# A change to a kernel

A Trainium2 kernel in Tile. Each change is traced through the code before it is run; then its result is given, and at the end why.

## The inputs

From the reference program:

~~~python
kernel_name = 'mk_xattn_ffn_d2_seqx_r8_df4a0a'
~~~

The reference program's inputs, by name, type and shape:

~~~text
x: float32 [64, 64, 128]
ctx_768: float32 [64, 64, 96]
mask_BxS_bf1: bool [64, 64]
mask_BxS2_bf1: bool [64, 64]
L0_xattn_Wq: float32 [128, 128]
L0_xattn_Wk: float32 [96, 128]
L0_xattn_Wv: float32 [96, 128]
L0_xattn_W_film_in: float32 [128, 256]
L0_xattn_b_film_in: float32 [256]
L0_xattn_W_film_out: float32 [128, 256]
L0_xattn_b_film_out: float32 [256]
L0_xattn_g_norm_in: float32 [128]
L0_xattn_b_norm_in: float32 [128]
L0_xattn_g_norm_out: float32 [128]
L0_xattn_b_norm_out: float32 [128]
L0_xattn_g_ffn: float32 [128]
L0_xattn_b_ffn: float32 [128]
L0_xattn_W1: float32 [128, 512]
L0_xattn_b1: float32 [512]
L0_xattn_W2: float32 [512, 128]
L0_xattn_b2: float32 [128]
L0_xattn_log_dt: float32 [128]
L0_xattn_A_re: float32 [128, 64]
L0_xattn_A_im: float32 [128, 64]
L0_xattn_C_re: float32 [128, 64]
L0_xattn_C_im: float32 [128, 64]
L0_xattn_D_skip: float32 [128]
L0_xattn_mod_gate: float32 []
L0_ffn_rw1: float32 [128, 512]
L0_ffn_rb1: float32 [512]
L0_ffn_rw2: float32 [512, 8]
L0_ffn_rb2: float32 [8]
L0_ffn_ew1: float32 [8, 128, 512]
L0_ffn_eb1: float32 [8, 512]
L0_ffn_ew2: float32 [8, 512, 128]
L0_ffn_eb2: float32 [8, 128]
L1_xattn_Wq: float32 [128, 128]
L1_xattn_bq: float32 [128]
L1_xattn_Wk: float32 [96, 128]
L1_xattn_bk: float32 [128]
L1_xattn_Wv: float32 [96, 128]
L1_xattn_bv: float32 [128]
L1_xattn_Wo: float32 [128, 128]
L1_xattn_bo: float32 [128]
L1_xattn_scale: float32 [1]
L1_ffn_Wg: float32 [8, 128]
L1_ffn_W1: float32 [8, 256, 128]
L1_ffn_b1: float32 [8, 256]
L1_ffn_A1: float32 [8, 16, 128]
L1_ffn_B1: float32 [8, 256, 16]
L1_ffn_W2: float32 [8, 128, 256]
L1_ffn_b2: float32 [8, 128]
L1_ffn_A2: float32 [8, 16, 256]
L1_ffn_B2: float32 [8, 128, 16]
L1_ffn_W3: float32 [8, 256, 128]
L1_ffn_b3: float32 [8, 256]
L1_ffn_A3: float32 [8, 16, 128]
L1_ffn_B3: float32 [8, 256, 16]
~~~

## The kernel

This version passes the check below.

~~~python
import math
from contextlib import ExitStack
import numpy as np
import concourse.bass as bass
import concourse.tile as tile
from concourse import mybir
from concourse._compat import with_exitstack
from concourse.masks import make_identity
F32 = mybir.dt.float32
I32 = mybir.dt.int32
U32 = mybir.dt.uint32
U8 = mybir.dt.uint8
AF = mybir.ActivationFunctionType
ALU = mybir.AluOpType
AX = mybir.AxisListType
PSUM = bass.MemoryType.PSUM
DRAM = bass.MemoryType.DRAM
P = 128
NT = 32
NG = 8
GT = 4
EPS = 1e-5
TAKEN = -3.0e38
MASKED = -1.0e30
E8 = 8
CAP = 512
NSLOT = E8 * CAP
PV = {}
_at = 0
for _n, _w in (
    ("log_dt", 1), ("D_skip", 1), ("g_ffn", 1), ("b_ffn", 1), ("b1", 4), ("rb1", 4),
    ("bq", 1), ("bk", 1), ("bv", 1), ("eb1", 32), ("lb1", 16), ("lb3", 16),
    ("A_re", 64), ("A_im", 64), ("C_re", 64), ("C_im", 64),
):
    PV[_n] = (_at, _w)
    _at += _w
NPV = _at
RV = {}
_at = 0
for _n, _w in (
    ("g_in", 128), ("b_in", 128), ("g_out", 128), ("b_out", 128), ("b2", 128), ("bo", 128),
    ("eb2", 1024), ("bf_in", 256), ("bf_out", 256), ("rb2", 8), ("mod_gate", 1), ("scale", 1),
):
    RV[_n] = (_at, _w)
    _at += _w
NRV = _at
def bc(ap, axis, n):
    a = ap.unsqueeze(axis)
    shape = list(a.shape)
    shape[axis] = n
    return a.to_broadcast(shape)
def pipelined(stages, beside=()):
    todo, live, beside = list(stages), [], list(beside)
    end = object()
    while todo or live:
        if todo:
            live.append(todo.pop(0))
        live = [s for s in live if next(s, end) is not end]
        beside = [s for s in beside if next(s, end) is not end]
    for s in beside:
        for _ in s:
            pass
@with_exitstack
def fused_kernel(ctx: ExitStack, tc: tile.TileContext, d, out):
    nc = tc.nc
    V, A, G, T = nc.vector, nc.scalar, nc.gpsimd, nc.tensor
    cst = ctx.enter_context(tc.tile_pool(name="cst", bufs=1))
    wk = ctx.enter_context(tc.tile_pool(name="wk", bufs=2))
    sm = ctx.enter_context(tc.tile_pool(name="sm", bufs=3))
    pst = ctx.enter_context(tc.tile_pool(name="pst", bufs=2, space=PSUM))
    psm = ctx.enter_context(tc.tile_pool(name="psm", bufs=4, space=PSUM))
    pss = ctx.enter_context(tc.tile_pool(name="pss", bufs=2, space=PSUM))
    dram = ctx.enter_context(tc.tile_pool(name="dram", bufs=1, space=DRAM))
    def pt():
        return pst.tile([P, 512], F32, tag="t", name="pt")
    def pm():
        return psm.tile([P, 512], F32, tag="m", name="pm")
    def ps():
        return pss.tile([P, 512], F32, tag="s", name="ps")
    def w4(tag, **kw):
        return wk.tile([P, GT, P], F32, tag=tag, name=tag, **kw)
    x_v = d["x"].rearrange("(n p) c -> p n c", p=P)
    ctx_v = d["ctx"].rearrange("(n p) c -> p n c", p=P)
    out_v = out.rearrange("(n p) c -> p n c", p=P)
    X = []
    for g in range(NG):
        X.append(cst.tile([P, GT, P], F32, tag=f"X{g}", name=f"X{g}"))
    ctxT = [cst.tile([96, 512], F32, tag=f"ctxT{g}", name=f"ctxT{g}") for g in range(NG)]
    nc.sync.dma_start(X[0], x_v[:, 0:GT, :])
    pv = cst.tile([P, NPV], F32, name="pv")
    nc.sync.dma_start(pv, d["pv"])
    rv = cst.tile([P, NRV], F32, name="rv")
    nc.scalar.dma_start(rv, d["rv"].to_broadcast([P, NRV]))
    def col(name, i=0):
        a, _ = PV[name]
        return pv[:, a + i : a + i + 1]
    def cols(name):
        a, w = PV[name]
        return pv[:, a : a + w]
    def row(name):
        a, w = RV[name]
        return rv[:, a : a + w]
    def load(name, shape, src, eng=nc.sync):
        t = cst.tile(shape, F32, tag=name, name=name)
        eng.dma_start(t, src)
        return t
    Wq0 = load("Wq0", [P, P], d["Wq0"])
    Wk0 = load("Wk0", [96, P], d["Wk0"])
    Wv0 = load("Wv0", [96, P], d["Wv0"])
    WF = load("WF", [P, 512], d["WF"])
    vm8 = cst.tile([P, NT, 64], U8, name="vm8")
    for b2 in range(2):
        nc.scalar.dma_start(
            vm8[64 * b2 : 64 * b2 + 64],
            bc(d["vmask"].rearrange("(n two) g -> two n g", two=2)[b2], 0, 64),
        )
    tm8 = cst.tile([P, NT], U8, name="tm8")
    nc.scalar.dma_start(tm8, d["tmask"])
    W1 = load("W1", [P, 512], d["W1"])
    W2 = load("W2", [P, 4, P], d["W2"].rearrange("(c p) e -> p c e", p=P))
    rw1 = load("rw1", [P, 512], d["rw1"])
    rw2 = load("rw2", [P, 4, E8], d["rw2"].rearrange("p (c e) -> p c e", e=E8))
    Wq1 = load("Wq1", [P, P], d["Wq1"])
    Wk1 = load("Wk1", [96, P], d["Wk1"])
    Wv1 = load("Wv1", [96, P], d["Wv1"])
    Wo1 = load("Wo1", [P, P], d["Wo1"])
    WgT = load("WgT", [P, E8], d["WgT"])
    lb2 = load("lb2", [E8, P], d["lb2"])
    ident = cst.tile([P, P], F32, name="ident")
    make_identity(nc, ident)
    ones = cst.tile([P, P], F32, name="ones")
    G.memset(ones, 1.0)
    mhalf = cst.tile([P, GT], F32, name="mhalf")
    G.memset(mhalf, -0.5)
    tri = cst.tile([P, P], F32, name="tri")
    G.affine_select(
        out=tri, in_=ones, compare_op=ALU.is_gt, fill=0.0, base=0, pattern=[[1, P]], channel_multiplier=-1
    )
    I2 = cst.tile([P, 64], F32, name="I2")
    V.tensor_tensor(I2, ident[:, 0:64], ident[:, 64:128], ALU.add)
    def block_mask(name, width, n):
        m = cst.tile([P, n], F32, tag=name, name=name)
        G.affine_select(
            out=m, in_=ones[:, 0:n], compare_op=ALU.is_ge, fill=0.0, base=0,
            pattern=[[-width, n]], channel_multiplier=1,
        )
        G.affine_select(
            out=m, in_=m, compare_op=ALU.is_ge, fill=0.0, base=width - 1,
            pattern=[[width, n]], channel_multiplier=-1,
        )
        return m
    m32 = block_mask("m32", 32, 4)
    m64 = block_mask("m64", 64, 2)
    m8 = block_mask("m8", 8, 16)
    mh = cst.tile([P, 4], F32, name="mh")
    V.tensor_reduce(mh, m8.rearrange("p (r h) -> p h r", h=4), AX.X, ALU.add)
    iota8 = cst.tile([P, E8], F32, name="iota8")
    G.iota(iota8, pattern=[[1, E8]], base=0, channel_multiplier=0, allow_small_or_imprecise_dtypes=True)
    tm4 = cst.tile([P, NT], F32, name="tm4")
    V.tensor_copy(tm4, tm8)
    V.tensor_scalar(tm4, tm4, 0.25, None, ALU.mult)
    mg = row("mod_gate")
    V.tensor_scalar(WF, WF, mg, None, ALU.mult)
    fb = cst.tile([P, 512], F32, name="fb")
    V.tensor_scalar(fb[:, 0:256], row("bf_in"), mg, None, ALU.mult)
    V.tensor_scalar(fb[:, 256:512], row("bf_out"), mg, None, ALU.mult)
    V.tensor_scalar(fb[:, 0:128], fb[:, 0:128], 1.0, None, ALU.add)
    V.tensor_scalar(fb[:, 256:384], fb[:, 256:384], 1.0, None, ALU.add)
    disp = dram.tile([NSLOT, P], F32, name="disp")
    eo_d = dram.tile([NSLOT, P], F32, name="eo_d")
    zero = cst.tile([P, 512], F32, name="zero")
    G.memset(zero, 0.0)
    nc.sync.dma_start(
        disp.rearrange("(p a b) c -> p a (b c)", p=P, b=4), bc(zero, 1, NSLOT // P // 4)
    )
    def ln_stats(src, keep=None):
        st = sm.tile([P, GT, 6], F32, tag="st", name="st")
        for j in range(GT):
            V.bn_stats(st[:, j, :], src[:, j, :])
        mv = keep if keep is not None else sm.tile([P, GT, 2], F32, tag="mv", name="mv")
        for j in range(GT):
            V.bn_aggr(mv[:, j, :], st[:, j, :])
        ve = sm.tile([P, GT], F32, tag="ve", name="ve")
        G.tensor_scalar(ve, mv[:, :, 1], EPS, None, ALU.add)
        G.tensor_tensor(mv[:, :, 1], ve, mhalf, ALU.pow)
        return mv
    def ln_apply(dst, src, mv):
        for j in range(GT):
            V.tensor_scalar(dst[:, j, :], src[:, j, :], mv[:, j, 0:1], mv[:, j, 1:2], ALU.subtract, ALU.mult)
    def to_features(src):
        t = pt()
        for j in range(GT):
            T.transpose(t[:, j * P : (j + 1) * P], src[:, j, :], ident)
        return t
    l0 = ExitStack()
    big = l0.enter_context(tc.tile_pool(name="big", bufs=1))
    stat = [big.tile([P, GT, 2], F32, tag=f"stat{g}", name=f"stat{g}") for g in range(NG)]
    cT = [big.tile([P, 512], F32, tag=f"cT{g}", name=f"cT{g}") for g in range(NG)]
    XC = [big.tile([P, P, 16], F32, tag=f"XC{h}", name=f"XC{h}") for h in range(2)]
    BT = big.tile([P, P, 64], F32, name="BT")
    def s4d_kernel():
        bt, x1 = BT.rearrange("p d l -> p (d l)"), XC[1].rearrange("p d n -> p (d n)")
        place = {}
        def s(tag, n=64, parts=P):
            at = place.setdefault(tag, sum(-(-w // 64) * 64 for w in width.values()))
            width[tag] = n
            assert at + n <= 2048
            return x1[0:parts, at : at + n]
        width = {}
        def tt(o, a, b, op, eng=G):
            eng.tensor_tensor(o, a, b, op)
            return o
        Are, Aim, Cre, Cim = (cols(n) for n in ("A_re", "A_im", "C_re", "C_im"))
        ebase = s("ebase")
        G.memset(ebase, math.e)
        fix = 1.0 - math.log(float(np.float32(math.e)))
        def exp_to(o, x, n):
            t = s("exc", n)
            G.tensor_tensor(o, ebase[:, 0:n], x, ALU.pow)
            G.tensor_scalar(t, x, fix, 1.0, ALU.mult, ALU.add)
            G.tensor_tensor(o, o, t, ALU.mult)
        dt = s("dt", 1)
        exp_to(dt, col("log_dt"), 1)
        are, th = s("are"), s("th")
        V.tensor_scalar(are, Are, dt, None, ALU.mult)
        V.tensor_scalar(th, Aim, dt, None, ALU.mult)
        er = s("er")
        exp_to(er, are, 64)
        k = s("k")
        V.tensor_scalar(k, th, 1.0 / (2 * math.pi), 12582912.0, ALU.mult, ALU.add)
        V.tensor_scalar(k, k, -12582912.0, None, ALU.add)
        c1 = 6.28125
        c2 = 0.00193500518798828125
        c3 = 2 * math.pi - c1 - c2
        for c in (c1, c2, c3):
            V.scalar_tensor_tensor(th, k, -c, th, ALU.mult, ALU.add)
        V.tensor_scalar(th, th, math.pi, -math.pi, ALU.min, ALU.max)
        sn, sh = s("sn"), s("sh")
        A.activation(sn, th, AF.Sin)
        A.activation(sh, th, AF.Sin, scale=0.5)
        cs = s("cs")
        tt(cs, sh, sh, ALU.mult)
        V.tensor_scalar(cs, cs, -2.0, 1.0, ALU.mult, ALU.add)
        zr, zi = s("zr0"), s("zi0")
        tt(zr, er, cs, ALU.mult)
        tt(zi, er, sn, ALU.mult)
        z1 = s("z1")
        V.tensor_scalar(z1, zr, -1.0, None, ALU.add)
        ta, tb = s("ta"), s("tb")
        nr, ni = s("nr"), s("ni")
        tt(ta, Cre, z1, ALU.mult)
        tt(tb, Cim, zi, ALU.mult)
        tt(nr, ta, tb, ALU.subtract)
        ta, tb = s("ta"), s("tb")
        tt(ta, Cre, zi, ALU.mult)
        tt(tb, Cim, z1, ALU.mult)
        tt(ni, ta, tb, ALU.add)
        q = s("q")
        ta, tb = s("ta"), s("tb")
        tt(ta, Are, Are, ALU.mult)
        tt(tb, Aim, Aim, ALU.mult)
        tt(q, ta, tb, ALU.add)
        V.reciprocal(q, q)
        V.tensor_scalar(q, q, 2.0, None, ALU.mult)
        yield
        Wr = bt[:, 0:4096].rearrange("p (l n) -> p l n", n=64)
        Wi = bt[:, 4096:6144].rearrange("p (l n) -> p l n", n=64)
        ta, tb = s("ta"), s("tb")
        tt(ta, nr, Are, ALU.mult)
        tt(tb, ni, Aim, ALU.mult)
        tt(ta, ta, tb, ALU.add)
        tt(Wr[:, 0, :], ta, q, ALU.mult)
        ta, tb = s("ta"), s("tb")
        tt(ta, ni, Are, ALU.mult)
        tt(tb, nr, Aim, ALU.mult)
        tt(ta, ta, tb, ALU.subtract)
        tt(Wi[:, 0, :], ta, q, ALU.mult)
        t1 = bt[:, 6144:8192].rearrange("p (l n) -> p l n", n=64)
        L = 1
        while L < 64:
            yield
            zrb, zib = bc(zr, 1, L), bc(zi, 1, L)
            tt(t1[:, 0:L], Wi[:, 0:L], zib, ALU.mult)
            tt(Wr[:, L : 2 * L], Wr[:, 0:L], zrb, ALU.mult)
            if L == 32:
                yield
            tt(Wr[:, L : 2 * L], Wr[:, L : 2 * L], t1[:, 0:L], ALU.subtract)
            if L < 32:
                tt(t1[:, 0:L], Wr[:, 0:L], zib, ALU.mult)
                tt(Wi[:, L : 2 * L], Wi[:, 0:L], zrb, ALU.mult)
                tt(Wi[:, L : 2 * L], Wi[:, L : 2 * L], t1[:, 0:L], ALU.add)
                ta, tb = s("ta"), s("tb")
                zr2, zi2 = s(f"zr{L.bit_length() % 2}"), s(f"zi{L.bit_length() % 2}")
                tt(ta, zr, zr, ALU.mult)
                tt(tb, zi, zi, ALU.mult)
                tt(zr2, ta, tb, ALU.subtract)
                tt(zi2, zr, zi, ALU.mult)
                tt(zi2, zi2, zi2, ALU.add)
                zr, zi = zr2, zi2
            L *= 2
        yield
        kp = s("kp")
        V.tensor_reduce(kp, Wr, AX.X, ALU.add)
        V.tensor_tensor(kp[:, 0:1], kp[:, 0:1], col("D_skip"), ALU.add)
        t = pt()
        T.transpose(t[0:64, 0:P], kp, ident)
        kT = s("kT", P, 64)
        V.tensor_copy(kT, t[0:64, 0:P])
        flip = s("flip", 127, 64)
        G.memset(flip, 0.0)
        G.affine_select(
            out=flip, in_=flip, compare_op=ALU.not_equal, fill=1.0, base=-63,
            pattern=[[1, 127]], channel_multiplier=1,
        )
        for l0_ in range(0, 64, 4):
            if l0_ % 16 == 0:
                yield
            t = pm()
            for i in range(4):
                l = l0_ + i
                for b2 in range(2):
                    T.matmul(
                        t[64 * b2 : 64 * b2 + 64, i * P : (i + 1) * P], flip[:, 63 - l : 127 - l], kT,
                        start=True, stop=True,
                    )
            A.copy(BT[:, :, l0_ : l0_ + 4].rearrange("p d l -> p l d"), t.rearrange("p (l d) -> p l d", l=4))
    wa = l0.enter_context(tc.tile_pool(name="wa", bufs=2))
    SC0 = 1.0 / float(np.sqrt(32).astype(np.float32))
    def attn0(g, pp, sh):
        if pp == 0:
            if g > 0:
                nc.sync.dma_start(X[g], x_v[:, GT * g : GT * g + GT, :])
            cx = wa.tile([P, GT, 96], F32, tag="cx", name="cx")
            nc.sync.dma_start(cx, ctx_v[:, GT * g : GT * g + GT, :])
            mv = ln_stats(X[g], stat[g])
            sh["xt"] = xt = w4("xt")
            ln_apply(xt, X[g], mv)
            t = pt()
            for j in range(GT):
                T.transpose(t[0:96, j * P : (j + 1) * P], cx[:, j, :], ident)
            A.copy(ctxT[g], t[0:96, :])
            t = to_features(xt)
            xT = wk.tile([P, 512], F32, tag="xT", name="xT")
            A.copy(xT, t)
            k = pm()
            T.matmul(k, Wk0, ctxT[g], start=True, stop=True)
            sh["Kz"] = Kz = wa.tile([P, 8, 4, 64], F32, tag="big", name="Kz")
            kv = k.rearrange("p (b k) -> p b k", k=64)
            for h in range(4):
                A.activation(Kz[:, :, h, :], kv, AF.Copy, scale=m32[:, h : h + 1])
            q = pm()
            T.matmul(q, Wq0, xT, start=True, stop=True)
            sh["qT"] = qT = wa.tile([P, 512], F32, tag="qT", name="qT")
            A.copy(qT, q)
            sh["mb"] = mb = wa.tile([P, GT, 64], F32, tag="mb", name="mb")
            V.tensor_scalar(mb, vm8[:, GT * g : GT * g + GT, :], -1.0, -MASKED, ALU.add, ALU.mult)
        yield
        s_ps = ps()
        for jj in range(2):
            j = 2 * pp + jj
            for b2 in range(2):
                T.matmul(
                    s_ps[64 * b2 : 64 * b2 + 64, jj * 256 : (jj + 1) * 256],
                    sh["qT"][:, j * P + 64 * b2 : j * P + 64 * b2 + 64], sh["Kz"][:, 2 * j + b2, :, :],
                    start=True, stop=True,
                )
        yield
        s = wa.tile([P, 8, 64], F32, tag="s", name="s")
        V.tensor_tensor(
            s.rearrange("p (j h) g -> p j h g", h=4), s_ps.rearrange("p (j h g) -> p j h g", j=2, h=4),
            bc(sh["mb"][:, 2 * pp : 2 * pp + 2, :], 2, 4), ALU.add,
        )
        mx = wa.tile([P, 8, 4, 8], F32, tag="mx", name="mx")
        rep = wa.tile([P, 8, 64], F32, tag="rep", name="rep")
        e = wa.tile([P, 8, 64], F32, tag="e", name="e")
        for n in range(4):
            for r in range(8):
                cur = s if n == 0 else rep
                V.max(mx[:, r, n, :], cur[:, r, :])
                V.match_replace(rep[:, r, :], mx[:, r, n, :], cur[:, r, :], TAKEN)
            if n == 0:
                V.tensor_tensor(e, s, mx[:, :, 0, 0:1].to_broadcast([P, 8, 64]), ALU.subtract)
                A.activation(e, e, AF.Exp, scale=SC0)
        V.scalar_tensor_tensor(e, rep, TAKEN, e, ALU.is_equal, ALU.mult)
        den = sm.tile([P, 8], F32, tag="den", name="den")
        V.tensor_reduce(den, e, AX.X, ALU.add)
        V.reciprocal(den, den)
        V.tensor_tensor(
            den.rearrange("p (j h) -> p j h", h=4), den.rearrange("p (j h) -> p j h", h=4),
            bc(tm4[:, GT * g + 2 * pp : GT * g + 2 * pp + 2], 2, 4), ALU.mult,
        )
        V.tensor_tensor(e, e, bc(den, 2, 64), ALU.mult)
        am = wa.tile([P, 2, 64], F32, tag="am", name="am")
        V.tensor_reduce(am, e.rearrange("p (j h) g -> p j g h", h=4), AX.X, ALU.add)
        am2 = wa.tile([P, 2, 2, 64], F32, tag="am2", name="am2")
        for b2 in range(2):
            A.activation(am2[:, :, b2, :], am, AF.Copy, scale=m64[:, b2 : b2 + 1])
        if pp == 0:
            mv = ln_stats(sh["xt"])
            sh["xl"] = xl = w4("xl")
            ln_apply(xl, sh["xt"], mv)
            G.tensor_tensor(xl, xl, bc(row("g_in"), 1, GT), ALU.mult)
            G.tensor_tensor(xl, xl, bc(row("b_in"), 1, GT), ALU.add)
        yield
        t = pt()
        for jj in range(2):
            T.transpose(t[:, jj * P : (jj + 1) * P], am2[:, jj, :, :].rearrange("p a g -> p (a g)"), ident)
        if pp == 0:
            sh["amT"] = wa.tile([P, 512], F32, tag="amT", name="amT")
        amT = sh["amT"]
        A.copy(amT[:, 256 * pp : 256 * pp + 256], t[:, 0:256])
        if pp == 0:
            return
        v = pm()
        for j in range(GT):
            T.matmul(v[:, j * P : (j + 1) * P], ctxT[g][:, j * P : (j + 1) * P], Wv0, start=True, stop=True)
        Vg = wa.tile([P, GT, P], F32, tag="Vg", name="Vg")
        A.copy(Vg.rearrange("p j c -> p (j c)"), v)
        c = pm()
        for j in range(GT):
            T.matmul(c[:, j * P : (j + 1) * P], Vg[:, j, :], amT[:, j * P : (j + 1) * P], start=True, stop=True)
        A.copy(cT[g], c)
        yield
        for p2 in range(2):
            f = film(g, p2, 0)
            xp = sh["xl"][:, 2 * p2 : 2 * p2 + 2, :]
            V.tensor_tensor(xp, xp, f[:, :, 0:128], ALU.mult)
            n = (GT * g + 2 * p2) % 16
            V.tensor_tensor(
                XC[g // 4][:, :, n : n + 2].rearrange("p d n -> p n d"), xp, f[:, :, 128:256], ALU.add
            )
    def film(g, pp, which):
        f_ps = pm()
        for jj in range(2):
            j = 2 * pp + jj
            T.matmul(
                f_ps[:, jj * 256 : (jj + 1) * 256], cT[g][:, j * P : (j + 1) * P],
                WF[:, 256 * which : 256 * which + 256], start=True, stop=True,
            )
        f = wa.tile([P, 2, 256], F32, tag="f", name="f")
        V.tensor_tensor(
            f, f_ps.rearrange("p (j c) -> p j c", j=2), bc(fb[:, 256 * which : 256 * which + 256], 1, 2), ALU.add
        )
        return f
    def conv(h):
        for d0 in range(0, P, 32):
            for b2 in range(2):
                r = slice(64 * b2, 64 * b2 + 64)
                y = pm()
                for dd in range(32):
                    T.matmul(
                        y[r, dd * 16 : (dd + 1) * 16], BT[r, d0 + dd, :], XC[h][r, d0 + dd, :],
                        start=True, stop=True,
                    )
                A.copy(XC[h][r, d0 : d0 + 32, :].rearrange("p d n -> p (d n)"), y[r, :])
                yield
    def post0(g):
        xt = w4("xt")
        ln_apply(xt, X[g], stat[g])
        xs = w4("xl")
        n0 = (GT * g) % 16
        for pp in range(2):
            f = film(g, pp, 1)
            yv = XC[g // 4][:, :, n0 + 2 * pp : n0 + 2 * pp + 2].rearrange("p d n -> p n d")
            xp = xs[:, 2 * pp : 2 * pp + 2, :]
            V.tensor_tensor(xp, yv, f[:, :, 0:128], ALU.mult)
            V.tensor_tensor(xp, xp, f[:, :, 128:256], ALU.add)
        G.tensor_tensor(xs, xt, xs, ALU.add)
        xtb = w4("xtb", bufs=3)
        G.tensor_tensor(xtb, xs, bc(row("b2"), 1, GT), ALU.add)
        mv = ln_stats(xs)
        yield
        hn = w4("hn")
        ln_apply(hn, xs, mv)
        t = to_features(hn)
        hT = wk.tile([P, 512], F32, tag="xT", name="hT")
        V.tensor_scalar(hT, t, col("g_ffn"), col("b_ffn"), ALU.mult, ALU.add)
        gl = wa.tile([P, 4, 512], F32, tag="big", name="gl")
        for c in range(4):
            h_ps = pm()
            T.matmul(h_ps, W1[:, c * P : (c + 1) * P], hT, start=True, stop=True)
            A.activation(gl[:, c, :], h_ps, AF.Gelu, bias=col("b1", c))
        yield
        o = pm()
        for j in range(GT):
            for c in range(4):
                T.matmul(
                    o[:, j * P : (j + 1) * P], gl[:, c, j * P : (j + 1) * P], W2[:, c, :],
                    start=(c == 0), stop=(c == 3),
                )
        yield
        V.tensor_tensor(xtb, o.rearrange("p (j c) -> p j c", j=GT), xtb, ALU.add)
        mv = ln_stats(xtb)
        on = w4("hn")
        ln_apply(on, xtb, mv)
        G.tensor_tensor(on, on, bc(row("g_out"), 1, GT), ALU.mult)
        G.tensor_tensor(on, on, bc(row("b_out"), 1, GT), ALU.add)
        G.tensor_tensor(X[g], X[g], on, ALU.add)
    def first_layer():
        s4d, conv0 = s4d_kernel(), conv(0)
        def halves():
            yield from s4d
        sh = [{} for _ in range(NG)]
        pipelined([attn0(g, pp, sh[g]) for g in range(4) for pp in range(2)], [s4d])
        pipelined([attn0(g, pp, sh[g]) for g in range(4, NG) for pp in range(2)], [conv0])
        pipelined([post0(g) for g in range(4)], [conv(1)])
        pipelined([post0(g) for g in range(4, NG)])
    first_layer()
    l0.close()
    if UPTO < 2:
        for g in range(NG):
            nc.sync.dma_start(out_v[:, GT * g : GT * g + GT, :], X[g])
        return
    l1 = ExitStack()
    ew = l1.enter_context(tc.tile_pool(name="ew", bufs=1))
    we = l1.enter_context(tc.tile_pool(name="we", bufs=2))
    ew1 = ew.tile([P, E8, 512], F32, name="ew1")
    ew2 = ew.tile([P, E8, 4, P], F32, name="ew2")
    for e in range(E8):
        nc.sync.dma_start(ew1[:, e, :], d["ew1"][e])
        nc.sync.dma_start(ew2[:, e, :, :], d["ew2"][e].rearrange("(c p) k -> p c k", p=P))
    ldif = ew.tile([P, NT], F32, name="ldif")
    kept = ew.tile([P, 2, NT], F32, name="kept")
    gidx = ew.tile([P, 2, NT], I32, name="gidx")
    sidx = ew.tile([P, 2, NT], I32, name="sidx")
    cum = ew.tile([P, NT + 1, E8], F32, name="cum")
    V.memset(cum[:, 0, :], 0.0)
    def route(g):
        n0, n1 = GT * g, GT * g + GT
        mv = ln_stats(X[g])
        xn = we.tile([P, GT, P], F32, tag="xn", name="xn", bufs=3)
        ln_apply(xn, X[g], mv)
        t = to_features(xn)
        xT = wk.tile([P, 512], F32, tag="xT", name="xT")
        A.copy(xT, t)
        hr = we.tile([P, 4, 512], F32, tag="h", name="hr")
        for c in range(4):
            h_ps = pm()
            T.matmul(h_ps, rw1[:, c * P : (c + 1) * P], xT, start=True, stop=True)
            A.activation(hr[:, c, :], h_ps, AF.Relu, bias=col("rb1", c))
        l_ps = ps()
        for j in range(GT):
            for c in range(4):
                T.matmul(
                    l_ps[:, j * E8 : (j + 1) * E8], hr[:, c, j * P : (j + 1) * P], rw2[:, c, :],
                    start=(c == 0), stop=(c == 3),
                )
        lg = sm.tile([P, GT, E8], F32, tag="lg", name="lg")
        V.tensor_tensor(
            lg, l_ps[:, 0 : GT * E8].rearrange("p (j e) -> p j e", e=E8), bc(row("rb2"), 1, GT), ALU.add
        )
        mx, oh, ef = top2(lg)
        V.tensor_tensor(ldif[:, n0:n1], mx[:, :, 1], mx[:, :, 0], ALU.subtract)
        sel = sm.tile([P, GT, E8], F32, tag="sel", name="sel")
        V.tensor_tensor(sel, oh[:, 0], oh[:, 1], ALU.add)
        for j in range(GT):
            V.tensor_tensor(cum[:, n0 + j + 1, :], cum[:, n0 + j, :], sel[:, j, :], ALU.add)
        p_ps = ps()
        T.matmul(p_ps[:, 0 : GT * E8], tri, sel.rearrange("p j e -> p (j e)"), start=True, stop=False)
        T.matmul(
            p_ps[:, 0 : GT * E8], ones, cum[:, n0:n1, :].rearrange("p j e -> p (j e)"), start=False, stop=True
        )
        po = sm.tile([P, 2, GT, E8], F32, tag="po", name="po")
        V.tensor_tensor(
            po, oh, bc(p_ps[:, 0 : GT * E8].rearrange("p (j e) -> p j e", e=E8), 1, 2), ALU.mult
        )
        pos = sm.tile([P, 2, GT], F32, tag="pos", name="pos")
        V.tensor_reduce(pos, po, AX.X, ALU.add)
        V.tensor_scalar(kept[:, :, n0:n1], pos, float(CAP), None, ALU.is_lt)
        pc = sm.tile([P, 2, GT], F32, tag="pc", name="pc")
        V.tensor_scalar(pc, pos, CAP - 1.0, None, ALU.min)
        V.scalar_tensor_tensor(pc, ef, float(CAP), pc, ALU.mult, ALU.add)
        V.tensor_copy(gidx[:, :, n0:n1], pc)
        V.tensor_scalar(pos, pos, float(CAP), 65536.0, ALU.is_ge, ALU.mult)
        V.tensor_tensor(pos, pos, pc, ALU.add)
        V.tensor_copy(sidx[:, :, n0:n1], pos)
        for j in range(GT):
            for k in range(2):
                scatter(xn[:, j, :], sidx[:, k, n0 + j : n0 + j + 1])
    def top2(lg):
        mx = sm.tile([P, GT, 8], F32, tag="mx8", name="mx8")
        ix = sm.tile([P, GT, 8], U32, tag="ix8", name="ix8")
        for j in range(GT):
            V.max(mx[:, j, :], lg[:, j, :])
            V.max_index(ix[:, j, :], mx[:, j, :], lg[:, j, :])
        ef = sm.tile([P, 2, GT], F32, tag="ef", name="ef")
        V.tensor_copy(ef, ix[:, :, 0:2].rearrange("p j k -> p k j"))
        oh = sm.tile([P, 2, GT, E8], F32, tag="oh", name="oh")
        for k in range(2):
            V.tensor_tensor(oh[:, k], bc(iota8, 1, GT), bc(ef[:, k, :], 2, E8), ALU.is_equal)
        return mx, oh, ef
    scattered = []
    def scatter(rows, idx):
        q = G.indirect_dma_start(
            out=disp[:, :], out_offset=bass.IndirectOffsetOnAxis(ap=idx, axis=0),
            in_=rows, in_offset=None, bounds_check=NSLOT - 1, oob_is_err=False,
        )
        for o in scattered:
            tc.declare_no_dep(q.ins, o.ins, reason="every slot is written by one token at most")
        scattered.append(q)
    def expert(e):
        dx = we.tile([P, 4, P], F32, tag="dx", name="dx")
        nc.sync.dma_start(dx, disp[e * CAP : (e + 1) * CAP, :].rearrange("(s p) c -> p s c", p=P))
        t = to_features(dx)
        dT = wk.tile([P, 512], F32, tag="xT", name="dT")
        V.tensor_copy(dT, t)
        h = we.tile([P, 4, 512], F32, tag="h", name="h")
        for c in range(4):
            h_ps = pm()
            T.matmul(h_ps, ew1[:, e, c * P : (c + 1) * P], dT, start=True, stop=True)
            if c % 2:
                V.tensor_scalar(h[:, c, :], h_ps, col("eb1", 4 * e + c), 0.0, ALU.add, ALU.max)
            else:
                A.activation(h[:, c, :], h_ps, AF.Relu, bias=col("eb1", 4 * e + c))
        o = pm()
        for j in range(4):
            for c in range(4):
                T.matmul(
                    o[:, j * P : (j + 1) * P], h[:, c, j * P : (j + 1) * P], ew2[:, e, c, :],
                    start=(c == 0), stop=(c == 3),
                )
        eo = we.tile([P, 4, P], F32, tag="eo", name="eo")
        V.tensor_tensor(
            eo, o.rearrange("p (j c) -> p j c", j=4), bc(row("eb2")[:, e * P : (e + 1) * P], 1, 4), ALU.add
        )
        nc.sync.dma_start(eo_d[e * CAP : (e + 1) * CAP, :].rearrange("(s p) c -> p s c", p=P), eo)
    def pair_weights(dif, n, pool):
        w = pool.tile([P, 2, n], F32, tag="pw", name="pw")
        A.activation(w[:, 1, :], dif, AF.Exp)
        V.tensor_scalar(w[:, 0, :], w[:, 1, :], 1.0, None, ALU.add)
        V.reciprocal(w[:, 0, :], w[:, 0, :])
        V.tensor_tensor(w[:, 1, :], w[:, 1, :], w[:, 0, :], ALU.mult)
        return w
    def combine(g, w):
        for j in range(GT):
            n = GT * g + j
            for k in range(2):
                ga = we.tile([P, P], F32, tag="ga", name="ga", bufs=8)
                G.indirect_dma_start(
                    out=ga, out_offset=None, in_=eo_d[:, :],
                    in_offset=bass.IndirectOffsetOnAxis(ap=gidx[:, k, n : n + 1], axis=0),
                    bounds_check=NSLOT - 1, oob_is_err=False,
                )
                V.scalar_tensor_tensor(X[g][:, j, :], ga, w[:, k, n : n + 1], X[g][:, j, :], ALU.mult, ALU.add)
    for g in range(NG):
        route(g)
    for e in range(E8):
        expert(e)
    w = pair_weights(ldif, NT, ew)
    V.tensor_tensor(w, w, kept, ALU.mult)
    for g in range(NG):
        combine(g, w)
    l1.close()
    if UPTO < 3:
        for g in range(NG):
            nc.sync.dma_start(out_v[:, GT * g : GT * g + GT, :], X[g])
        return
    lw = ctx.enter_context(tc.tile_pool(name="lw", bufs=1))
    W1e = lw.tile([P, E8, 256], F32, name="W1e")
    W3e = lw.tile([P, E8, 256], F32, name="W3e")
    W2e = lw.tile([P, E8, 2, P], F32, name="W2e")
    nc.sync.dma_start(W1e, d["lW1"].rearrange("p (e h) -> p e h", e=E8))
    nc.sync.dma_start(W3e, d["lW3"].rearrange("p (e h) -> p e h", e=E8))
    nc.sync.dma_start(W2e, d["lW2"].rearrange("p (e c h) -> p e c h", e=E8, c=2))
    with tc.tile_pool(name="lora", bufs=1) as lp:
        lo = {}
        for n in ("A1", "B1", "A2", "B2", "A3", "B3"):
            w_ = d["l" + n].shape[1]
            lo[n] = lp.tile([16, E8, w_ // E8], F32, name="l" + n)
            nc.scalar.dma_start(lo[n], d["l" + n].rearrange("r (e k) -> r e k", e=E8))
        for e in range(0, E8, 2):
            for W, a_, b_ in ((W1e, "A1", "B1"), (W3e, "A3", "B3")):
                u = pm()
                for i in range(2):
                    T.matmul(u[:, 256 * i : 256 * i + 256], lo[a_][:, e + i, :], lo[b_][:, e + i, :], start=True, stop=True)
                wv = W[:, e : e + 2, :].rearrange("p e h -> p (e h)")
                V.tensor_tensor(wv, u, wv, ALU.add)
            u = pm()
            for i in range(2):
                for c in range(2):
                    at = (2 * i + c) * P
                    T.matmul(
                        u[:, at : at + P], lo["A2"][:, e + i, c * P : (c + 1) * P], lo["B2"][:, e + i, :],
                        start=True, stop=True,
                    )
            wv = W2e[:, e : e + 2].rearrange("p e c h -> p (e c h)")
            V.tensor_tensor(wv, u, wv, ALU.add)
    rms = lw.tile([P, 4], F32, name="rms")
    V.tensor_scalar(rms, m32, row("scale"), None, ALU.mult)
    l2 = ExitStack()
    wf = l2.enter_context(tc.tile_pool(name="wf", bufs=2))
    w1 = l2.enter_context(tc.tile_pool(name="wf1", bufs=1))
    vmk = w1.tile([P, 8, 2, 8], F32, name="vmk")
    for a in range(2):
        V.tensor_copy(vmk[:, :, a, :], m64[:, a : a + 1].unsqueeze(2).to_broadcast([P, 8, 8]))
    smk = w1.tile([P, 4, 2, 2], F32, name="smk")
    for a in range(2):
        V.tensor_copy(smk[:, :, a, :], m64[:, a : a + 1].unsqueeze(2).to_broadcast([P, 4, 2]))
    Vz = [w1.tile([P, 8, 16, 9], F32, tag=f"Vz{i}", name=f"Vz{i}") for i in range(2)]
    for i in range(2):
        V.tensor_copy(
            Vz[i][:, :, :, 8], bc(vmk[:, :, :, 0].rearrange("p a b -> p (a b)"), 1, 8)
        )
    def attn1(g):
        mv = ln_stats(X[g])
        xn = w4("xt")
        ln_apply(xn, X[g], mv)
        G.tensor_tensor(X[g], X[g], bc(row("bo"), 1, GT), ALU.add)
        t = to_features(xn)
        xT = wk.tile([P, 512], F32, tag="xT", name="xT")
        A.copy(xT, t)
        q = pm()
        T.matmul(q, Wq1, xT, start=True, stop=True)
        qb = wf.tile([P, 512], F32, tag="qb", name="qb")
        A.activation(qb, q, AF.Identity, bias=col("bq"))
        k = pm()
        T.matmul(k, Wk1, ctxT[g], start=True, stop=True)
        kb = wf.tile([P, 512], F32, tag="kb", name="kb")
        A.activation(kb, k, AF.Identity, bias=col("bk"))
        Qz = wf.tile([P, 8, 4, 64], F32, tag="Qz", name="Qz")
        Kz = wf.tile([P, 8, 4, 64], F32, tag="Kz", name="Kz")
        for i in range(4):
            V.tensor_scalar(
                Qz[:, :, i, :], qb.rearrange("p (b q) -> p b q", q=64), rms[:, i : i + 1], None, ALU.mult
            )
            V.tensor_scalar(
                Kz[:, :, i, :], kb.rearrange("p (b q) -> p b q", q=64), mh[:, i : i + 1], None, ALU.mult
            )
        vz = Vz[g % 2]
        for b0 in range(0, 8, 4):
            v = pm()
            for b in range(4):
                for i in range(2):
                    T.matmul(
                        v[64 * i : 64 * i + 64, b * P : (b + 1) * P],
                        ctxT[g][:, (b0 + b) * 64 : (b0 + b) * 64 + 64], Wv1, start=True, stop=True,
                    )
            for b in range(4):
                V.tensor_tensor(
                    vz[:, b0 + b, :, 0:8], v[:, b * P : (b + 1) * P].rearrange("p (h c) -> p h c", c=8),
                    vmk.rearrange("p a b c -> p (a b) c"), ALU.mult,
                )
        o_all = pm()
        for j in range(GT):
            av = pss.tile([P, 2, 144], F32, tag="s", name="av")
            for bb in range(2):
                b = 2 * j + bb
                s_ps = pm()
                for rr in range(2):
                    T.matmul(
                        s_ps[:, rr * 256 : (rr + 1) * 256], Qz[:, b, 2 * rr : 2 * rr + 2, :], Kz[:, b, :, :],
                        start=True, stop=True,
                    )
                sv = s_ps.rearrange("p (h k) -> p h k", k=64)
                mxs = sm.tile([P, 8], F32, tag="mxs", name="mxs")
                V.tensor_reduce(mxs, sv, AX.X, ALU.max)
                e = wf.tile([P, 8, 64], F32, tag="e1", name="e1")
                V.tensor_tensor(e, sv, bc(mxs, 2, 64), ALU.subtract)
                A.activation(e, e, AF.Exp)
                ef = e.rearrange("p h k -> p (h k)")
                t = pt()
                for i in range(4):
                    T.transpose(t[:, i * P : (i + 1) * P], ef[:, i * P : (i + 1) * P], ident)
                eT = wf.tile([P, 512], F32, tag="eT", name="eT")
                A.copy(eT, t)
                vb = vz[:, b].rearrange("p (rr r2 hp h2) c -> p rr hp r2 (h2 c)", rr=2, r2=2, hp=2)
                for i in range(4):
                    T.matmul(
                        av[:, bb, i * 36 : (i + 1) * 36], eT[:, i * P : (i + 1) * P], vb[:, i // 2, i % 2, :, :],
                        start=True, stop=True,
                    )
            a9 = av.rearrange("p b (h c) -> p (b h) c", c=9)
            rc = sm.tile([P, 2, 16], F32, tag="rc", name="rc")
            V.reciprocal(rc.rearrange("p b h -> p (b h)"), a9[:, :, 8])
            V.tensor_tensor(rc, rc, bc(smk.rearrange("p a b c -> p (a b c)"), 1, 2), ALU.mult)
            on = wf.tile([P, 2, P], F32, tag="on", name="on")
            V.tensor_tensor(
                on.rearrange("p b (h c) -> p (b h) c", c=8), a9[:, :, 0:8],
                bc(rc.rearrange("p b h -> p (b h)"), 2, 8), ALU.mult,
            )
            for bb in range(2):
                T.matmul(
                    o_all[:, (2 * j + bb) * 64 : (2 * j + bb) * 64 + 64], on[:, bb, :], I2, start=True, stop=True
                )
        oT = wf.tile([P, 512], F32, tag="oT", name="oT")
        A.activation(oT, o_all, AF.Identity, bias=col("bv"))
        o = pm()
        for j in range(GT):
            T.matmul(o[:, j * P : (j + 1) * P], oT[:, j * P : (j + 1) * P], Wo1, start=True, stop=True)
        V.tensor_tensor(X[g], o.rearrange("p (j c) -> p j c", j=GT), X[g], ALU.add)
    for g in range(NG):
        attn1(g)
    l2.close()
    if UPTO < 4:
        for g in range(NG):
            nc.sync.dma_start(out_v[:, GT * g : GT * g + GT, :], X[g])
        return
    wg = ctx.enter_context(tc.tile_pool(name="wg", bufs=2))
    def ffn1(g):
        mv = ln_stats(X[g])
        xn = w4("xt")
        ln_apply(xn, X[g], mv)
        t = to_features(xn)
        xT = wk.tile([P, 512], F32, tag="xT", name="xT")
        A.copy(xT, t)
        l_ps = ps()
        for j in range(GT):
            T.matmul(l_ps[:, j * E8 : (j + 1) * E8], xT[:, j * P : (j + 1) * P], WgT, start=True, stop=True)
        lg = sm.tile([P, GT, E8], F32, tag="lg", name="lg")
        V.tensor_copy(lg, l_ps[:, 0 : GT * E8].rearrange("p (j e) -> p j e", e=E8))
        mx, oh, _ = top2(lg)
        dif = sm.tile([P, GT], F32, tag="dif", name="dif")
        V.tensor_tensor(dif, mx[:, :, 1], mx[:, :, 0], ALU.subtract)
        w = pair_weights(dif, GT, sm)
        V.tensor_tensor(oh, oh, bc(w, 3, E8), ALU.mult)
        gate = sm.tile([P, GT, E8], F32, tag="gate", name="gate")
        V.tensor_tensor(gate, oh[:, 0], oh[:, 1], ALU.add)
        t = ps()
        for j in range(GT):
            T.transpose(t[0:E8, j * P : (j + 1) * P], gate[:, j, :], ident)
        gT = wg.tile([E8, 512], F32, tag="gT", name="gT")
        V.tensor_copy(gT, t[0:E8, :])
        b_ps = pm()
        for j in range(GT):
            T.matmul(b_ps[:, j * P : (j + 1) * P], gT[:, j * P : (j + 1) * P], lb2, start=True, stop=True)
        V.tensor_tensor(X[g], b_ps.rearrange("p (j c) -> p j c", j=GT), X[g], ALU.add)
        for e in range(E8):
            gg = wg.tile([P, 2, 512], F32, tag="gg", name="gg")
            for c in range(2):
                h1 = pm()
                T.matmul(h1, W1e[:, e, c * P : (c + 1) * P], xT, start=True, stop=True)
                h3 = pm()
                T.matmul(h3, W3e[:, e, c * P : (c + 1) * P], xT, start=True, stop=True)
                s1 = wg.tile([P, 512], F32, tag="s1", name="s1", bufs=3)
                A.activation(s1, h1, AF.Silu, bias=col("lb1", 2 * e + c))
                V.scalar_tensor_tensor(gg[:, c, :], h3, col("lb3", 2 * e + c), s1, ALU.add, ALU.mult)
            y = pss.tile([P, 512], F32, tag="s", name="y")
            for j in range(GT):
                for c in range(2):
                    T.matmul(
                        y[:, j * P : (j + 1) * P], gg[:, c, j * P : (j + 1) * P], W2e[:, e, c, :],
                        start=(c == 0), stop=(c == 1),
                    )
            yg = wg.tile([P, GT, P], F32, tag="yg", name="yg", bufs=3)
            V.tensor_tensor(yg, y.rearrange("p (j c) -> p j c", j=GT), bc(gate[:, :, e], 2, P), ALU.mult)
            G.tensor_tensor(X[g], X[g], yg, ALU.add)
        nc.sync.dma_start(out_v[:, GT * g : GT * g + GT, :], X[g])
    for g in range(NG):
        ffn1(g)
UPTO = 4
_SHAPE = (64, 64, 128)
def _layout(i):
    f = lambda n: np.asarray(i[n])
    a0, f0, a1, f1 = "L0_xattn_", "L0_ffn_", "L1_xattn_", "L1_ffn_"
    def chunks(v):
        return v.reshape(-1, P).T
    order = np.arange(P).reshape(2, 2, 2, 2, 8).transpose(0, 2, 1, 3, 4).ravel()
    vec = {
        "log_dt": f(a0 + "log_dt")[:, None], "D_skip": f(a0 + "D_skip")[:, None],
        "g_ffn": f(a0 + "g_ffn")[:, None], "b_ffn": f(a0 + "b_ffn")[:, None],
        "b1": chunks(f(a0 + "b1")), "rb1": chunks(f(f0 + "rb1")),
        "bq": f(a1 + "bq")[:, None], "bk": f(a1 + "bk")[:, None], "bv": f(a1 + "bv")[order][:, None],
        "eb1": chunks(f(f0 + "eb1").ravel()), "lb1": chunks(f(f1 + "b1").ravel()),
        "lb3": chunks(f(f1 + "b3").ravel()),
        "A_re": f(a0 + "A_re"), "A_im": f(a0 + "A_im"), "C_re": f(a0 + "C_re"), "C_im": f(a0 + "C_im"),
    }
    rows = {
        "g_in": f(a0 + "g_norm_in"), "b_in": f(a0 + "b_norm_in"), "g_out": f(a0 + "g_norm_out"),
        "b_out": f(a0 + "b_norm_out"), "b2": f(a0 + "b2"), "bo": f(a1 + "bo"), "eb2": f(f0 + "eb2").ravel(),
        "bf_in": f(a0 + "b_film_in"), "bf_out": f(a0 + "b_film_out"), "rb2": f(f0 + "rb2"),
        "mod_gate": f(a0 + "mod_gate").reshape(1), "scale": f(a1 + "scale").reshape(1),
    }
    d = {
        "x": f("x").reshape(-1, P),
        "ctx": f("ctx_768").reshape(-1, 96),
        "tmask": f("mask_BxS_bf1").reshape(NT, P).T.view(np.uint8),
        "vmask": f("mask_BxS2_bf1").view(np.uint8),
        "pv": np.concatenate([vec[n] for n in PV], axis=1),
        "rv": np.concatenate([rows[n] for n in RV])[None, :],
        "Wq0": f(a0 + "Wq"), "Wk0": f(a0 + "Wk"), "Wv0": f(a0 + "Wv"),
        "WF": np.concatenate([f(a0 + "W_film_in"), f(a0 + "W_film_out")], axis=1),
        "W1": f(a0 + "W1"), "W2": f(a0 + "W2"),
        "rw1": f(f0 + "rw1"),
        "rw2": f(f0 + "rw2").reshape(4, P, E8).transpose(1, 0, 2).reshape(P, -1),
        "ew1": f(f0 + "ew1"), "ew2": f(f0 + "ew2"),
        "Wq1": f(a1 + "Wq"), "Wk1": f(a1 + "Wk"), "Wv1": f(a1 + "Wv"), "Wo1": f(a1 + "Wo")[order],
        "WgT": f(f1 + "Wg").T, "lb2": f(f1 + "b2"),
        "lW1": f(f1 + "W1").transpose(2, 0, 1).reshape(P, -1),
        "lW3": f(f1 + "W3").transpose(2, 0, 1).reshape(P, -1),
        "lW2": f(f1 + "W2").reshape(E8, P, 2, P).transpose(3, 0, 2, 1).reshape(P, -1),
        "lA1": f(f1 + "A1").transpose(1, 0, 2).reshape(16, -1),
        "lA2": f(f1 + "A2").transpose(1, 0, 2).reshape(16, -1),
        "lA3": f(f1 + "A3").transpose(1, 0, 2).reshape(16, -1),
        "lB1": f(f1 + "B1").transpose(2, 0, 1).reshape(16, -1),
        "lB2": f(f1 + "B2").transpose(2, 0, 1).reshape(16, -1),
        "lB3": f(f1 + "B3").transpose(2, 0, 1).reshape(16, -1),
    }
    return {k: np.ascontiguousarray(v) for k, v in d.items()}
def kernel(**inputs):
    import concourse.bacc as bacc
    from concourse.bass_utils import run_bass_kernel_spmd
    arrays = {f"in_{k}": v for k, v in _layout(inputs).items()}
    nc = bacc.Bacc("TRN2", target_bir_lowering=False, num_devices=1)
    d = {
        k[3:]: nc.dram_tensor(k, v.shape, mybir.dt.from_np(v.dtype), kind="ExternalInput").ap()
        for k, v in arrays.items()
    }
    out = nc.dram_tensor("out_0", (NT * P, P), F32, kind="ExternalOutput").ap()
    with tile.TileContext(nc) as tc:
        fused_kernel(tc, d, out)
    r = run_bass_kernel_spmd(nc, [arrays], core_ids=[0])
    return r.results[0]["out_0"].reshape(_SHAPE)
~~~

## The check

Each version is built for the chip and then run in the instruction-level simulator with its race detector on. The run must end, and the outputs must be finite and agree with the reference within bounds. A version can fail by a data race, a semaphore race, a deadlock, NaN or inf, wrong values, a read of memory that it has not written, or a refusal by the build. The simulator fills memory that was never written with NaN and refuses most reads of bytes that still belong to an earlier tile. Tile gives a tile its slot at its first write; tiles of one tag take their slots in the order in which the code first writes them, while other ready work may be reordered; a deadlock over slots is found when the kernel is built.

## Change 1, to the kernel above

~~~diff
--- before.py
+++ after.py
@@ -226,6 +226,7 @@
         V.tensor_scalar(th, Aim, dt, None, ALU.mult)
         er = s("er")
         exp_to(er, are, 64)
+        yield
         k = s("k")
         V.tensor_scalar(k, th, 1.0 / (2 * math.pi), 12582912.0, ALU.mult, ALU.add)
         V.tensor_scalar(k, k, -12582912.0, None, ALU.add)
@@ -244,6 +245,7 @@
         zr, zi = s("zr0"), s("zi0")
         tt(zr, er, cs, ALU.mult)
         tt(zi, er, sn, ALU.mult)
+        yield
         z1 = s("z1")
         V.tensor_scalar(z1, zr, -1.0, None, ALU.add)
         ta, tb = s("ta"), s("tb")
@@ -278,7 +280,8 @@
         t1 = bt[:, 6144:8192].rearrange("p (l n) -> p l n", n=64)
         L = 1
         while L < 64:
-            yield
+            if L > 4:
+                yield
             zrb, zib = bc(zr, 1, L), bc(zi, 1, L)
             tt(t1[:, 0:L], Wi[:, 0:L], zib, ALU.mult)
             tt(Wr[:, L : 2 * L], Wr[:, 0:L], zrb, ALU.mult)
@@ -313,7 +316,7 @@
             pattern=[[1, 127]], channel_multiplier=1,
         )
         for l0_ in range(0, 64, 4):
-            if l0_ % 16 == 0:
+            if l0_ % 32 == 0:
                 yield
             t = pm()
             for i in range(4):
@@ -421,6 +424,7 @@
             T.matmul(c[:, j * P : (j + 1) * P], Vg[:, j, :], amT[:, j * P : (j + 1) * P], start=True, stop=True)
         A.copy(cT[g], c)
         yield
+        assert g != 4 or "free" in sh
         for p2 in range(2):
             f = film(g, p2, 0)
             xp = sh["xl"][:, 2 * p2 : 2 * p2 + 2, :]
@@ -429,6 +433,7 @@
             V.tensor_tensor(
                 XC[g // 4][:, :, n : n + 2].rearrange("p d n -> p n d"), xp, f[:, :, 128:256], ALU.add
             )
+        sh["done"] = True
     def film(g, pp, which):
         f_ps = pm()
         for jj in range(2):
@@ -453,7 +458,7 @@
                         start=True, stop=True,
                     )
                 A.copy(XC[h][r, d0 : d0 + 32, :].rearrange("p d n -> p (d n)"), y[r, :])
-                yield
+            yield
     def post0(g):
         xt = w4("xt")
         ln_apply(xt, X[g], stat[g])
@@ -496,16 +501,20 @@
         G.tensor_tensor(on, on, bc(row("g_out"), 1, GT), ALU.mult)
         G.tensor_tensor(on, on, bc(row("b_out"), 1, GT), ALU.add)
         G.tensor_tensor(X[g], X[g], on, ALU.add)
-    def first_layer():
-        s4d, conv0 = s4d_kernel(), conv(0)
-        def halves():
-            yield from s4d
-        sh = [{} for _ in range(NG)]
-        pipelined([attn0(g, pp, sh[g]) for g in range(4) for pp in range(2)], [s4d])
-        pipelined([attn0(g, pp, sh[g]) for g in range(4, NG) for pp in range(2)], [conv0])
-        pipelined([post0(g) for g in range(4)], [conv(1)])
-        pipelined([post0(g) for g in range(4, NG)])
-    first_layer()
+    def convolutions():
+        yield from s4d_kernel()
+        shared[4]["free"] = True
+        for h in range(2):
+            while "done" not in shared[4 * h + 3]:
+                yield
+            yield from conv(h)
+    shared = [{} for _ in range(NG)]
+    pipelined(
+        [attn0(g, pp, shared[g]) for g in range(NG) for pp in range(2)]
+        + [iter(()), iter(())] + [post0(g) for g in range(4)],
+        [convolutions()],
+    )
+    pipelined([post0(g) for g in range(4, NG)])
     l0.close()
     if UPTO < 2:
         for g in range(NG):
~~~

### Trace

1. The hunks in order.
 - `s4d_kernel`: a `yield` after `exp_to(er, are, 64)`. Scratch is in `XC[1]`.
 - A `yield` after `tt(zi, er, sn, ALU.mult)`.
 - The doubling loop yields only for `L > 4`. `Wr`, `Wi` and `t1` lie in `BT`.
 - The `BT` build yields at `l0_ % 32 == 0` instead of 16. PSUM tag `m`.
 - `attn0`: `assert g != 4 or "free" in sh` before the film writes to `XC`.
 - `sh["done"] = True` at the end of the pp=1 path.
 - `conv`: the yield moves out of the `b2` loop, so there are two `y` tiles of tag `m` per step and four steps instead of eight.
 - `first_layer` is replaced by `convolutions()`, a `shared` list, one long pipeline of 16 attention stages, two empty iterators and `post0(0..3)`, then `post0(4..7)`.

2. Timing model. `pipelined` adds one stage per trip, advances all live stages in order, then advances the beside generator. Stage i gets its n-th `next` at trip i+n-1. `attn0` with pp=0 has three yields and returns on its fourth `next`. With pp=1 it has four yields and ends on the fifth. Stage index is 2g+pp, so group g writes `cT[g]` at trip 2g+4, then writes `XC` and sets `done` at trip 2g+5. That gives trip 11 for g=3, 13 for g=4 and 19 for g=7.

3. Yields of `s4d_kernel`: after `er` (1), after `zi` (2), after `q` (3), L=8 (4), L=16 (5), L=32 at its head (6) and inside (7), after the loop (8), `l0_`=0 (9), `l0_`=32 (10). The 11th `next`, at trip 10, builds the last 32 columns of `BT`, ends the generator and sets `shared[4]["free"]`. Does the assert see it? It is evaluated for g=4 only at trip 13, and only by pp=1, because pp=0 has returned. It holds, with three trips in hand.

4. Is `XC[1]` scratch still in use when group 4 writes there? The scratch tiles `kT` and `flip` are last read by the matmuls of trip 10. The first film write into `XC[1]` comes at trip 13, later in code order, and both are views of one tile, so the write-after-read dependency is tracked. Groups 0 to 3 write `XC[0]` (`g // 4` is 0), which the scratch never touches.

5. Do the new yields inside `s4d_kernel` let anyone touch its data? Between `er` and `k`, and between `zi` and `z1`, the attention stages use `wa`, `wk`, `sm`, `stat`, `ctxT`, `X` and the PSUM pools. `BT` and `XC[1]` are untouched until step 4's point. The local `sh` there is a different name from the dict. For L=1, 2, 4 without yields the operations are the same in the same sequence. Values are unaltered.

6. `convolutions` after trip 10: `while "done" not in shared[3]` yields once at trip 10. At trip 11 the stages run first and stage 7 sets `done`, so `conv(0)` begins in that same trip. Groups 0, 1 and 2 were done at trips 5, 7 and 9. Every column n of `XC[0]` (0, 2, ..., 14, two wide) is therefore written before the matmul that reads it. `conv(0)` does d0=0, 32, 64, 96 at trips 11 to 14 and ends at trip 15. It then waits for `shared[7]`, set at trip 19, and `conv(1)` runs at trips 19 to 22, ending at 23. It reads `XC[1]` after groups 4 to 7 (trips 13, 15, 17, 19), all earlier in code order.

7. `post0(0)` is stage 18 (16 attention stages plus two `iter(())`, each of which ends on its first `next`). It reads `XC[0]` at trip 18, after its last `A.copy` at trip 14. `post0(1..3)` start at trips 19 to 21. `post0(3)` ends at trip 24, so the loop outlasts `conv(1)`, and the trailing `for s in beside` would drain it anyway. `post0(4)` belongs to the second pipeline, after `conv(1)`. `X[g]` is altered in the fourth step of `post0`, from trip 21, well after `attn0(g)` used it.

8. Slots where attention and `post0` now overlap. Tag `xl`, two slots: `xl(6)` lives over trips 14 to 17, `xl(7)` over 16 to 19. `xs` of `post0(0)` takes a slot at trip 18 and is read by `ln_apply(hn, xs, mv)` at trip 19. At trip 18 the live ones are `xl(7)` and `xs(0)`, exactly two. At trip 19 stage 15 finishes `xl(7)`, stage 18 finishes `xs(0)`, and only then does stage 19 write `xs(1)`. Without the two empty stages `post0` would start at trip 16 and this would be tighter. As printed it fits.

9. Tag `big` in `wa`, two slots: `Kz(7)` is written at trip 14 and last read by stage 15's score matmul at trip 16. `gl(0)` is first written at trip 19 and read at 20. `gl(1)` is written at trip 20 after stage 18's `o` matmuls, so `gl(2)` at trip 21 finds `gl(0)` finished. Tag `xt`: `xt(7)` is last read at trip 16, and `post0(0)` writes its own at 18. Tag `mv`, three slots: one is held by a `post0` between steps 1 and 2, the rest end within a step. `xtb` keeps three slots: `post0(0)` ends at trip 21 before `post0(3)` writes its own in that trip.

10. PSUM tag `m`, four slots: does `o`, held from step 3 to step 4 of `post0`, starve the others now that `conv` uses two `y` per step? At trip 20 `o(0)` is written, followed by four `h_ps`, two `f_ps` and two `y`, each consumed in its own step. With slots taken from a free pool, `o` holds one and three rotate. At trip 21 `post0(0)` reads `o(0)` before `post0(1)` writes `o(1)`. The reader of `o(0)` needs only `xtb` and `o(0)`, nothing later, so no cycle forms. In this pipeline tag `s` is used by attention alone, with the score tile of stage i read before stage i+1 writes its own in the same trip.

11. Is any slot cycle created in the continuous run from group 3 to group 4? `Kz`, `qT`, `mb`, `amT` of group g end by trip 2g+4. `mb` ends at 2g+3, and `amT`, written at 2g+3, ends at 2g+4. The next user of the slot, group g+2, writes `Kz`, `qT` and `mb` at 2g+4, after `Kz`'s last read at 2g+2 and `mb`'s at 2g+3, and writes `amT` at 2g+7. This spacing already applied within each half.

12. `conv` with the moved yield: each `b2` pass still writes rows `r` of its own `y`, then copies only rows `r` back into the `d0` block it read. Shapes are [64, 512] both ways. No pool, tile or operand was added, so no space question arises. `shared`, `s4d_kernel` and `conv` are bound before `convolutions()` first advances. The Trainium skill says rows of activation sets cost reloads on a switch. That is time only.

13. Weighing: the riskiest new access is the write of group 4 into `XC[1]` while it serves as scratch, closed by trip 10 against 13 and by the `free` assert. Next is `conv(1)` against group 7, closed by `while "done" not in shared[4 * h + 3]`. Slot counts fit at the overlap. The forecast is a pass.

Verdict before the run: it passes the check (chance of passing: 91 in 100).

### Result

The version passed the check.

## Why change 1 passed

A near version deadlocked:

~~~text
DeadlockException: Deadlock detected!
Tile xl_2746 (needed by I-2752, InstTensorTensor from kernel.py::467) is waiting for a slot of tag 'xl' (without tag= or offset=, a tile's tag is its name) of pool 'wk' (bufs=2); all of that tag's slots are held by xl_2317, xl_2729.
Tile f_2848 (needed by I-2849, InstTensorTensor from kernel.py::442) is waiting for a slot of tag 'f' (without tag= or offset=, a tile's tag is its name) of pool 'wa' (bufs=2); all of that tag's slots are held by f_2750, f_2757.
[cut]
~~~

From that version to this one:

~~~diff
--- before.py
+++ after.py
@@ -227,4 +227,5 @@
         er = s("er")
         exp_to(er, are, 64)
+        yield
         k = s("k")
         V.tensor_scalar(k, th, 1.0 / (2 * math.pi), 12582912.0, ALU.mult, ALU.add)
@@ -245,4 +246,5 @@
         tt(zr, er, cs, ALU.mult)
         tt(zi, er, sn, ALU.mult)
+        yield
         z1 = s("z1")
         V.tensor_scalar(z1, zr, -1.0, None, ALU.add)
@@ -279,5 +281,6 @@
         L = 1
         while L < 64:
-            yield
+            if L > 4:
+                yield
             zrb, zib = bc(zr, 1, L), bc(zi, 1, L)
             tt(t1[:, 0:L], Wi[:, 0:L], zib, ALU.mult)
@@ -314,5 +317,5 @@
         )
         for l0_ in range(0, 64, 4):
-            if l0_ % 16 == 0:
+            if l0_ % 32 == 0:
                 yield
             t = pm()
@@ -422,4 +425,5 @@
         A.copy(cT[g], c)
         yield
+        assert g != 4 or "free" in sh
         for p2 in range(2):
             f = film(g, p2, 0)
@@ -500,4 +504,5 @@
     def convolutions():
         yield from s4d_kernel()
+        shared[4]["free"] = True
         for h in range(2):
             while "done" not in shared[4 * h + 3]:
@@ -506,5 +511,6 @@
     shared = [{} for _ in range(NG)]
     pipelined(
-        [attn0(g, pp, shared[g]) for g in range(NG) for pp in range(2)] + [post0(g) for g in range(4)],
+        [attn0(g, pp, shared[g]) for g in range(NG) for pp in range(2)]
+        + [iter(()), iter(())] + [post0(g) for g in range(4)],
         [convolutions()],
     )
~~~

The deciding place is tag `xl` of pool `wk`, two slots, where attention and `post0` overlap. Counting trips from 0, `xl(6)` lives over trips 14 to 17 and `xl(7)` over 16 to 19. With `[iter(()), iter(())]`, `post0(0)` is stage 18: its `xs = w4("xl")` is written at trip 18, after `xl(6)` ended, so two slots hold `xl(7)` and `xs(0)`. At trip 19 stage 15 ends `xl(7)`, stage 18 ends `xs(0)` by `ln_apply(hn, xs, mv)`, and then stage 19 writes `xs(1)`.

The near version lacks the empty stages, so `post0(0)` is stage 16. At trip 16 stage 14 writes `xl(7)`, and `post0(0)` asks for a third slot. The message fits: `xl_2746` (`xs`) waits on `xl_2317` and `xl_2729`, by position likely `xl(6)` and `xl(7)`. The films of `post0(0)` hold both `f` slots (`f_2750`, `f_2757`), since their readers, I-2752 first among them, write the missing `xs`. The next film, `f_2848`, likely group 6's at trip 17, cannot get a slot, so `xl(6)` never ends.

The deciding rule, that tiles of one tag take slots in the code's first-write order, is the check's; the two waits are in the message, and the link that closes the cycle, from `f_2848` to the last reader of `xl(6)`, is read from the code. No program was produced, so nothing reached a chip.

The trace in hindsight. The forecast was right. Step 8 decided it: it counted `xl` at trips 18 and 19 and named the two empty stages. Its remark that starting at trip 16 "would be tighter" understates the matter: there the count is three tiles for two slots, and the near version deadlocked. Tag `f`, the other half of the cycle, was not counted; it closes because each film's tiles are read in their own step once `xs` has a slot. The pass settles the slot doubts of steps 8 to 11 in the build, and the scratch doubt of step 4 in the simulator. No step rested on left-out lines.

To carry over. When two software-pipelined phases that share pool tags are joined, count the live tiles of each shared tag at the seam, trip by trip, and check that the reader that frees a slot does not need a second tag held by the waiter.
